# A change to a kernel

A Trainium2 kernel in raw Bass. Each change is traced through the code before it is run; then its result is given, and at the end why.

## The inputs

From the reference program:

~~~python
kernel_name = 'mk_metaformer_d1_conv_nchw128_r2_5d9802'
~~~

The reference program's inputs, by name, type and shape:

~~~text
x: float32 [4, 64, 32, 32]
L0_conv_wq: float32 [64, 64]
L0_conv_wk: float32 [64, 64]
L0_conv_wv: float32 [64, 64]
L0_conv_rel_x: float32 [4, 7]
L0_conv_rel_y: float32 [4, 7]
L0_ffn_ffn_w1: float32 [33, 19, 64, 256]
L0_ffn_ffn_b1: float32 [33, 19, 256]
L0_ffn_ffn_w2: float32 [33, 19, 256, 64]
L0_ffn_ffn_b2: float32 [33, 19, 64]
L0_ffn_wq: float32 [33, 19, 64, 64]
L0_ffn_wk: float32 [33, 19, 64, 64]
L0_ffn_wv: float32 [33, 19, 64, 64]
L0_ffn_wo: float32 [33, 19, 64, 64]
L0_ffn_attn_mask: bool [33, 19]
L0_ffn_ffn_mask: bool [33, 19]
~~~

## The kernel

This version passes the check below. Parts that the changes do not touch are left out, as marked.

~~~python
from contextlib import ExitStack
import concourse.bass as bass
from concourse import mybir
F32 = mybir.dt.float32
F32R = mybir.dt.float32r
I32 = mybir.dt.int32
U32 = mybir.dt.uint32
U8 = mybir.dt.uint8
ALU = mybir.AluOpType
ACT = mybir.ActivationFunctionType
X = mybir.AxisListType.X
P = 128
C = 64
HH, WW = 32, 32
NPOS = HH * WW
COLS = 2 * NPOS
KS, PAD = 7, 3
HP, WP = HH + 2 * PAD, WW + 2 * PAD
BR, BC = 8, 16
KR, KC = BR + KS - 1, BC + KS - 1
NKEY = KR * KC
NCH, CH = 3, 103
NPAIR = 16
XROW, YROW = 64, 96
TX, TY = 32 + KC - 1, 32 + KR - 1
NB, NOPS, HID = 33, 19, 256
NTILE = 16
NT = 2 * NTILE
# ... lines 29 to 37 stand in the diff
    with ExitStack() as ctx:
        def sb(name, shape, dt=F32):
            return ctx.enter_context(nc.sbuf_tensor(name, shape, dt))
        def sem(name):
            return ctx.enter_context(nc.semaphore(name))
# ... lines 43 to 49 stand in the diff
        wv_bd = sb("wv_bd", [P, P])
        rel_tab = sb("rel_tab", [C, TX + TY])
        tabs = sb("tabs", [P, (KC + KR) * 2 * 32])
        gx = tabs[:, 0:KC * 64].rearrange("p (s a r) -> p s a r", a=2, r=32)
        gy = tabs[:, KC * 64:(KC + KR) * 64].rearrange("p (s a r) -> p s a r", a=2, r=32)
# ... lines 55 to 58 left out
        x2 = sb("x2", [P, 2, HH, WW])
        xc = sb("xc", [P, COLS])
        sq = sb("sq", [P, COLS])
        h2 = sb("h2", [P, COLS])
# ... lines 63 to 91 left out
        pr = sb("pr", [P, 2, NPOS])
        w1d = sb("w1d", [P, HID])
        w1_hi = sb("w1_hi", [P, HID], F32R)
        w1_st = sb("w1_st", [P, HID], F32R)
        w2p = sb("w2p", [P, W2COLS])
# ... lines 97 to 104 stand in the diff
            info_read section_done ffn_done table_ready table_spilled table_loaded
            inv_ready aw_loaded fw_loaded fold_ready fold_a fold_d g_ready g_high g_low
            vo_ready vo_copied s_ready s_negmax s_exp s_rinv s_prob s_turned s_pt s_pv
# ... lines 108 to 114 stand in the diff
        readers = 5
        def routing(eng):
            name = eng.engine.name
            op, entry, step, cur, last, stride, am, fm, n_att, n_ffn, event = (
                eng.alloc_register(f"{name}_{k}")
# ... lines 120 to 124 left out
            def load_next():
                eng.wait_ge(S["table_loaded"], 16)
                eng.wait_ge(S["decided"], sections() + 1)
                eng.sem_inc(S["passed"], 1)
                eng.load(op, idx8[0:1, 0:1])
                at = (eng.snap(op, min_val=0, max_val=NOPS - 1) * (NB + 1)
                      + eng.snap(cur, min_val=0, max_val=NB))
                eng.load(entry, table[0:1, bass.ds(at, 1)])
                eng.sem_inc(S["info_read"], 1)
                eng.reg_alu(step, entry, 2, op=ALU.arith_shift_right)
                eng.reg_alu(am, entry, 1, op=ALU.bitwise_and)
                eng.reg_alu(fm, entry, 2, op=ALU.bitwise_and)
                eng.reg_add(cur, step, 1)
                eng.reg_alu(cur, cur, NB, op=ALU.min)
            def run_event(attention, feed_forward):
# ... lines 140 to 150 left out
                load_next()
            def run(attention, feed_forward):
                eng.reg_mov(last, step)
                with eng.Fori(step, NB, stride):
                    run_event(attention, feed_forward)
                    eng.reg_alu(stride, step, last, op=ALU.subtract)
                    eng.reg_mov(last, step)
# ... lines 158 to 165 stand in the diff
            for h in range(2):
                sp.dma_start(wqk[C * h:C * h + C, h, :], w_qk).then_inc(S["w_loaded"], 16)
            sp.dma_start(masks_xy[:], masks).then_inc(S["c_loaded"], 16)
            for b in range(4):
                sp.dma_start(k_aug[C:P, b, :, :], key_onehot).then_inc(S["c_loaded"], 16)
            sp.wait_ge(S["table_ready"], 1)
            sp.dma_start(next_steps, ahead_i[:]).then_inc(S["table_spilled"], 16)
            sp.wait_ge(S["table_spilled"], 16)
            sp.dma_start(table[:], next_steps.rearrange("p n -> (p n)").unsqueeze(0)
                         ).then_inc(S["table_loaded"], 16)
            def attention(a, f, ev, row):
                sp.wait_ge(S["fold_d"], a + 1)
                sp.dma_start(wa[:], attn_pack[bass.ds(row, 1)].rearrange("o c k d -> (o c) k d")
                             ).then_inc(S["aw_loaded"], 16)
            def feed_forward(a, f, ev, row):
                sp.wait_ge(S["ffn_done"], f + 1)
                for h in range(2):
                    sp.dma_start(w1d[C * h:C * h + C, :],
                                 ffn_w1[bass.ds(row, 1)].rearrange("o c k -> (o c) k")
                                 ).then_inc(S["fw_loaded"], 16)
                sp.dma_start(w2p[:], ffn_pack[bass.ds(row, 1)].rearrange("o p k -> (o p) k")
                             ).then_inc(S["fw_loaded"], 16)
            load_next, run, sections = routing(sp)
            load_next()
            run(attention, feed_forward)
            base = sp.snap(4 * sp.snap(sections()))
            for j in range(4):
                sp.wait_ge(S["summed"], base + j + 1)
                sp.sem_inc(S["passed"], 1)
                for h in range(2):
                    sp.dma_start(o_parts[j // 2][h][:, (j % 2) * 512:(j % 2) * 512 + 512],
                                 osum[C * h:C * h + C, j * 512:j * 512 + 512]).then_inc(S["stored"], 16)
            sp.wait_ge(S["stored"], 16 * 8)
        @block.gpsimd
        def _(pool):
            nc.gpsimd.memset(ones_c[:], 1.0)
            nc.gpsimd.memset(wqk[:], 0.0)
            nc.gpsimd.memset(wv_bd[:], 0.0).then_inc(S["w_zeroed"], 1)
# ... lines 204 to 210 left out
            nc.gpsimd.memset(vo_bd[:], 0.0).then_inc(S["zeroed"], 1)
            def stage(b2, hb, xb, p, early=False):
                if early:
                    if xb == 0:
                        pool.wait_ge(S["q_copied"], 8)
# ... lines 216 to 219 left out
                for h in range(2):
                    src = q_aug[:, bass.ds(2 * h + b2, 1), bass.ds(BR * hb, BR), BC * xb:BC * xb + BC]
                    ins = nc.gpsimd.tensor_tensor(
                        q_st[:, xb, h, :].rearrange("p (a r c) -> p a r c", a=1, c=BC), src,
                        ones_c[:].unsqueeze(2).unsqueeze(3).broadcast_to([P, 1, BR, BC]), ALU.mult)
# ... lines 225 to 227 left out
                src = v_pad[:, bass.ds(b2, 1), bass.ds(BR * hb, KR), BC * xb:BC * xb + KC]
                nc.gpsimd.tensor_tensor(
                    v_st[:, xb, 0:NKEY].rearrange("p (a r c) -> p a r c", a=1, c=KC), src,
                    ones_c[:].unsqueeze(2).unsqueeze(3).broadcast_to([P, 1, KR, KC]), ALU.mult
# ... lines 232 to 243 left out
            def add_up(j):
                s = slice(j * 512, j * 512 + 512)
                nc.gpsimd.tensor_tensor(osum[:, s], x2f[:, s], h2[:, s], ALU.add
                                        ).then_inc(S["summed"], 1)
            load_next, run, sections = routing(pool)
            load_next()
            for j in range(4):
                pool.wait_ge(S["normed"], 4 + j + 1)
# ... lines 252 to 258 left out
                for j in range(4):
                    pool.wait_ge(S["z_ready"], 4 * f + j + 1)
                    pool.sem_inc(S["passed"], 1)
                    add_up(j)
# ... lines 263 to 298 stand in the diff
                    mm.then_inc(S["tab_ready"], 1)
            for j in range(4):
                for h in range(2):
                    k = 2 * j + h
                    if k == 3:
                        pe.wait_ge(S["tab_copied"], 4)
                    if k > 3:
                        pe.wait_ge(S["v_copied"], k - 3)
                    nc.tensor.matmul(ps[:, QKBANK[k], :], wqk[:, h, :], h2[:, j * 512:j * 512 + 512],
                                     start=True, stop=True).then_inc(S["qk_ready"], 1)
            h4 = h2.rearrange("p (a h w) -> p a h w", a=2, w=WW)
            for w in range(WW):
                k, cols = w // 8, slice(w % 8 * 64, w % 8 * 64 + 64)
                if w % 8 == 0:
                    pe.wait_ge(S["q_copied"], QKBANK.index(BBANK[k]) + 1)
                    pe.wait_ge(S["k_copied"], QKBANK.index(BBANK[k]) + 1)
                nc.tensor.matmul(ps[0:C, BBANK[k], cols], gx[:, (-w) % KC, :, :].rearrange("p a r -> p (a r)"),
                                 h4[:, :, :, w], start=True, stop=True)
                mm = nc.tensor.matmul(ps[C:P, BBANK[k], cols],
                                      gy[:, (-w) % KR, :, :].rearrange("p a r -> p (a r)"),
                                      h4[:, :, w, :], start=True, stop=True)
                if w % 8 == 7:
                    mm.then_inc(S["bias_ready"], 1)
            def scores(b2, hb, xb, p, early=False):
# ... lines 323 to 325 left out
                for h in range(2):
                    mm = nc.tensor.matmul(
# ... lines 328 to 330 left out
                mm.then_inc(S["scores_ready"], 1)
            def turn_values(pp, p, first=False):
# ... lines 333 to 335 left out
                for c in range(NCH):
                    mm = nc.tensor.transpose(ps[0:CH, 6, c * P:c * P + P],
                                             v_st[:, pp, c * CH:c * CH + CH], eye[:])
                mm.then_inc(S["v_turned"], 1)
            def turn_probs(pp, p, first=False):
# ... lines 341 to 343 left out
                for h in range(2):
                    for c in range(NCH):
                        mm = nc.tensor.transpose(ps[0:CH, 4 + h, c * P:c * P + P],
                                                 prob[:, pp, h, c * CH:c * CH + CH], eye[:])
                mm.then_inc(S["probs_turned"], 1)
            def mix(pp, p, first=False):
                pe.wait_ge(S["pt_copied"], p + 1)
                pe.wait_ge(S["vk_copied"], p + 1)
                if not first:
                    pe.wait_ge(S["mixed"], p)
                for c in range(NCH):
                    for h in range(2):
                        mm = nc.tensor.matmul(ps[C * h:C * h + C, 7, 0:P],
                                              v_key[0:CH, pp, c, C * h:C * h + C],
# ... lines 358 to 364 stand in the diff
            turn_probs(0, 0, first=True)
            pe.wait_ge(S["bias_added"], 16)
            turn_values(0, 0, first=True)
            def rest_of_first(b2, hb):
# ... lines 369 to 376 left out
            with pe.Fori(2, 8) as r:
                b2 = pe.snap(r // 4)
                hb = pe.snap(r % 4)
                for xb in range(2):
                    p = 2 * r + xb - 2
                    turn_probs(xb, p)
# ... lines 383 to 399 stand in the diff
                pe.sem_inc(S["passed"], 1)
                for h in range(2):
                    nc.tensor.matmul(ps[C * h:C * h + C, 0, 0:C], wa[:, 0, :], wa[:, 1, :],
                                     start=True, stop=True)
                    mm = nc.tensor.matmul(ps[C * h:C * h + C, 1, 0:C], wa[:, 2, :], wa[:, 3, :],
                                          start=True, stop=True)
                mm.then_inc(S["fold_ready"], 1)
                base = pe.snap(NT * a)
                parts = pe.snap(16 * pe.snap(a + f))
                def queries(b2, c):
                    if (b2, c) == (1, 1):
                        pe.wait_ge(S["g_low"], 8 * a + 4)
                    s0 = b2 * NPOS + c * 512
                    nc.tensor.matmul(ps[:, GBANK[2 * b2 + c], :], qk_bd[:], h2[:, s0:s0 + 512],
                                     start=True, stop=True).then_inc(S["g_ready"], 1)
                def values(b2, chunks, bank):
                    for i, c in enumerate(chunks):
                        s0 = b2 * NPOS + c * P
                        mm = nc.tensor.matmul(ps[:, bank + i // 4, (i % 4) * P:(i % 4) * P + P],
                                              h2[:, s0:s0 + P], vo_bd[:], start=True, stop=True)
                    mm.then_inc(S["vo_ready"], 1)
                def tile_scores(n):
# ... lines 422 to 428 left out
                    for c in range(2):
                        for part in range(2):
                            mm = nc.tensor.matmul(ps[:, 2 * h + c, :], g_st[:, b2, h, q0:q0 + P],
                                                  h_st[:, b2, h, part, c * 512:c * 512 + 512],
                                                  start=(part == 0), stop=(part == 1))
                    mm.then_inc(S["s_ready"], 1)
                def tile_turn(n):
# ... lines 436 to 440 left out
                    for c in range(NKC):
                        mm = nc.tensor.transpose(ps[:, 4 + c // 4, (c % 4) * P:(c % 4) * P + P],
                                                 pr[:, n % 2, c * P:c * P + P], eye[:])
                    mm.then_inc(S["s_turned"], 1)
                def mix_chunk(k, c):
                    g, cols = k // 2, slice(k % 2 * 256, k % 2 * 256 + 256)
                    if c == 0:
# ... lines 448 to 452 left out
                        if k == 4:
                            pe.wait_ge(S["decided"], a + f + 2)
                        if k >= 4 and k % 2 == 0:
                            pe.wait_ge(S["a_stored"], 4 * a + g - 1)
                    for h in range(2):
                        mm = nc.tensor.matmul(ps[C * h:C * h + C, 7 - g % 2, cols],
# ... lines 459 to 461 left out
                    if k % 2 == 1 and c == NKC - 1:
                        mm.then_inc(S["s_pv"], 1)
# ... lines 464 to 471 left out
                for n in range(NT):
# ... lines 473 to 493 left out
                    if n == 14:
                        pe.wait_ge(S["a_stored"], 4 * a + 1)
                        turn_row(7)
                for c in range(NKC):
                    mix_chunk(NT // 4 - 1, c)
            def feed_forward(a, f, ev, row):
                pe.wait_ge(S["normed"], 8)
# ... lines 501 to 503 left out
                def up(t):
                    b2, s0 = t // 2, t % 2 * 512
                    for h in range(2):
# ... lines 507 to 510 left out
                        for c in range(2):
                            for part in range(2):
                                mm = nc.tensor.matmul(ps[:, 2 * h + c, :], w1_st[:, c * P:c * P + P],
                                                      h_st[:, b2, h, part, s0:s0 + 512],
                                                      start=(part == 0), stop=(part == 1))
                        mm.then_inc(S["hid_ready"], 1)
                def down(t):
                    pe.wait_ge(S["relu_act"], 8 * f + 2 * t + 2)
                    pe.wait_ge(S["relu_dve"], 8 * f + 2 * t + 2)
                    src = hid if t % 2 == 0 else hid2
                    for c in range(2):
                        for h in range(2):
                            mm = nc.tensor.matmul(ps[C * h:C * h + C, 4 + t % 3, :],
                                                  w2p[:, c * C:c * C + C], src[:, 2 * h + c, :],
                                                  start=(c == 0), stop=(c == 1))
                    mm.then_inc(S["hid_down"], 1)
# ... lines 527 to 533 left out
                turn_row(7)
                up(3)
                down(2)
                down(3)
            run(attention, feed_forward)
        @block.scalar
# ... lines 540 to 564 stand in the diff
                for tab, at, n in ((gx, 0, KC), (gy, TX, KR)):
                    src = ps[C * h:C * h + C, 7, at:at + 1]
                    shifted = bass.AP(tensor=src.tensor, offset=src.offset,
                                      ap=[list(src.ap[0]), [1, n], [1, 32]])
                    nc.scalar.copy(tab[C * h:C * h + C, :, h, :], shifted
                                   ).then_inc(S["tab_copied"], 1)
            for j in range(4):
                act.wait_ge(S["v_ready"], j + 1)
                r0 = PAD + 16 * (j % 2)
                nc.scalar.copy(v_pad[:, j // 2, r0:r0 + 16, PAD:PAD + WW],
                               ps[:, VBANK[j], :].rearrange("p (r w) -> p r w", w=WW)
                               ).then_inc(S["v_copied"], 1)
            for j in range(4):
                for h in range(2):
                    act.wait_ge(S["qk_ready"], 2 * j + h + 1)
                    nc.scalar.copy(q_aug[0:C, 2 * h + j // 2, 16 * (j % 2):16 * (j % 2) + 16, :],
                                   ps[0:C, QKBANK[2 * j + h], :].rearrange("p (r w) -> p r w", w=WW)
                                   ).then_inc(S["q_copied"], 1)
            def exps(pp, p, early=False):
# ... lines 584 to 586 left out
                for h in range(2):
                    ins = nc.scalar.activation(prob[:, pp, h, 0:NKEY], ps[:, 2 * pp + h, 0:NKEY],
                                               ACT.Exp, bias=negmax[:, pp, h:h + 1],
                                               accum_out=rowsum[:, pp, h:h + 1])
                ins.then_inc(S["exp_done"], 1)
            def copy_turned(pp, p, early=False):
                act.wait_ge(S["probs_turned"], p + 1)
                if not early:
                    act.wait_ge(S["pv_done"], p - 1)
                for h in range(2):
                    ins = nc.scalar.copy(prob_t[0:CH, pp, h, :, :],
                                         ps[0:CH, 4 + h, 0:NCH * P].rearrange("p (c q) -> p c q", c=NCH))
                ins.then_inc(S["pt_copied"], 1)
            exps(0, 0, early=True)
            exps(1, 1, early=True)
            for pp in range(2):
                copy_turned(pp, pp, early=True)
                exps(pp, pp + 2)
            with act.Fori(1, 7) as r:
# ... lines 606 to 615 stand in the diff
                nc.scalar.copy(h_st[rows, t // 2, h, 0, t % 2 * 512:t % 2 * 512 + 512],
                               h2[rows, t * 512:t * 512 + 512]).then_inc(S["high_low_act"], 1)
            def low(parts, t, h):
                act.wait_ge(S["high_low_dve"], parts + 4 * t + 2 + 2 * h)
                s = slice(t % 2 * 512, t % 2 * 512 + 512)
                nc.scalar.copy(h_st[C * (1 - h):C * (1 - h) + C, t // 2, h, 1, s],
                               h_f[C * h:C * h + C, t // 2, h, 1, s]).then_inc(S["high_low_act"], 1)
            load_next, run, sections = routing(act)
            load_next()
            for t in range(2):
                act.wait_ge(S["normed"], 4 + t + 1)
# ... lines 627 to 630 left out
            def attention(a, f, ev, row):
                base = act.snap(NT * a)
                parts = act.snap(16 * act.snap(a + f))
                def query_high(b2, c, h):
                    act.wait_ge(S["g_ready"], 4 * a + 2 * b2 + c + 1)
                    nc.scalar.copy(g_st[C * h:C * h + C, b2, h, c * 512:c * 512 + 512],
                                   ps[C * h:C * h + C, GBANK[2 * b2 + c], :]
                                   ).then_inc(S["g_high"], 1)
                def copy_values(i, b2, c0, bank, banks):
                    act.wait_ge(S["vo_ready"], 3 * a + i + 1)
                    nc.scalar.copy(vk[:, b2, c0:c0 + 4 * banks, :],
                                   ps[:, bank:bank + banks, :].rearrange("p b (c d) -> p (b c) d", c=4)
                                   ).then_inc(S["vo_copied"], 1)
# ... lines 644 to 659 left out
                copy_values(0, 0, 0, 4, 2)
# ... lines 661 to 663 left out
                between = {1: lambda: (query_high(0, 1, 0), query_high(0, 1, 1)),
# ... lines 665 to 667 left out
                           5: lambda: high(2, 1), 7: lambda: copy_values(1, 1, 0, 6, 1),
                           8: lambda: low(parts, 2, 0),
                           9: lambda: (copy_values(2, 1, 4, 6, 1), low(parts, 2, 1)),
# ... lines 671 to 676 left out
                for n in range(NT):
# ... lines 678 to 683 left out
                    nc.scalar.copy(prt[:, n // 8 % 2, n % 2, :, q0:q0 + P],
                                   ps[:, 4:6, :].rearrange("p b (c q) -> p (b c) q", c=4)
                                   ).then_inc(S["s_pt"], 1)
                    if n in between:
                        between[n]()
            def feed_forward(a, f, ev, row):
                act.wait_ge(S["normed"], 8)
                act.wait_ge(S["fw_loaded"], 48 * (f + 1))
                nc.scalar.copy(w1_st[0:C, :], w1d[0:C, :]).then_inc(S["w1_act"], 1)
# ... lines 693 to 713 left out
                    high(t, 0)
                    high(t, 1)
                    low(parts + 16, t, 0)
                    low(parts + 16, t, 1)
# ... lines 718 to 728 stand in the diff
                    steps[0] += 1
                    ins.then_inc(S["dve_step"], 1)
                    dve.wait_ge(S["dve_step"], steps[0])
                dve.wait_ge(S["m_loaded"], 48)
                step(nc.vector.memset(ahead[:], 4.0 * NB))
                step(nc.vector.tensor_copy(kinds[:], masks8[:]))
                step(nc.vector.scalar_tensor_tensor(kinds[:, 0, :], kinds[:, 1, :], 2.0, kinds[:, 0, :],
                                                    ALU.mult, ALU.add))
                step(nc.vector.tensor_scalar(kinds[:, 1, :], kinds[:, 0, :], 0.0, 4.0 * NB,
                                             ALU.is_equal, ALU.mult))
                step(nc.vector.tensor_tensor(kinds[:, 0, :], kinds[:, 0, :], iota[:], ALU.add))
                step(nc.vector.tensor_tensor(ahead[:, 0, 0:NB], kinds[:, 0, :], kinds[:, 1, :], ALU.max))
                by, at = 1, 0
                while by < NB:
                    step(nc.vector.tensor_tensor(ahead[:, 1 - at, 0:NB], ahead[:, at, 0:NB],
# ... lines 744 to 767 stand in the diff
                    dve.wait_ge(S["qk_ready"], 2 * j + h + 1)
                    r0 = PAD + 16 * (j % 2)
# ... lines 770 to 776 stand in the diff
                    at = C * by_row + 32 * h
                    if not by_row:
                        dst = q_aug[XROW:XROW + 32, 2 * h:2 * h + 2, :, 8 * k:8 * k + 8].rearrange(
                            "p a r w -> p w a r")
# ... lines 781 to 783 left out
                    nc.vector.tensor_tensor(
                        dst, ps[at:at + 32, BBANK[k], :].rearrange("p (w a r) -> p w a r", w=8, a=2),
                        masks_xy[at:at + 32, 8 * k:8 * k + 8].unsqueeze(2).unsqueeze(3)
# ... lines 787 to 789 left out
            def maxima(pp, p):
                dve.wait_ge(S["scores_ready"], p + 1)
                nc.vector.tensor_reduce(negmax[:, pp, :], ps[:, 2 * pp:2 * pp + 2, 0:NKEY], X, ALU.max,
                                        negate=True).then_inc(S["negmax_ready"], 1)
            def normalise(pp, p):
                dve.wait_ge(S["exp_done"], p + 1)
                nc.vector.reciprocal(rinv[:, pp, :], rowsum[:, pp, :]).then_inc(S["rinv_ready"], 1)
                dve.wait_ge(S["rinv_ready"], p + 1)
                for h in range(2):
                    ins = nc.vector.tensor_scalar(prob[:, pp, h, 0:NKEY], prob[:, pp, h, 0:NKEY],
                                                  rinv[:, pp, h:h + 1], None, ALU.mult)
                ins.then_inc(S["probs_ready"], 1)
            def copy_values(pp, p, early=False):
                dve.wait_ge(S["v_turned"], p + 1)
                if not early:
                    dve.wait_ge(S["pv_done"], p - 1)
                nc.vector.tensor_copy(v_key[0:CH, pp, :, :],
                                      ps[0:CH, 6, 0:NCH * P].rearrange("p (c d) -> p c d", c=NCH)
                                      ).then_inc(S["vk_copied"], 1)
            def add_mixed(b2, hb, xb, p):
                dve.wait_ge(S["pv_done"], p + 1)
                win = x2[:, bass.ds(b2, 1), bass.ds(BR * hb, BR), BC * xb:BC * xb + BC]
                nc.vector.tensor_tensor(win, win,
                                        ps[:, 7, 0:P].rearrange("p (a r c) -> p a r c", a=1, c=BC),
                                        ALU.add).then_inc(S["mixed"], 1)
# ... lines 815 to 817 left out
            normalise(0, 0)
            add_bias(2, 1)
            add_bias(3, 1)
            copy_values(0, 0, early=True)
            normalise(1, 1)
            maxima(0, 2)
            copy_values(1, 1, early=True)
            add_mixed(0, 0, 0, 0)
            normalise(0, 2)
            maxima(1, 3)
            copy_values(0, 2)
            add_mixed(0, 0, 1, 1)
            with dve.Fori(1, 7) as r:
                b2 = dve.snap(r // 4)
                hb = dve.snap(r % 4)
                for xb in range(2):
                    p = 2 * r + xb
                    normalise(1 - xb, p + 1)
# ... lines 836 to 846 stand in the diff
                    dve.wait_ge(S["info_read"], readers * ev + readers)
                dve.sem_inc(S["passed"], 1)
                nc.vector.max(top8[:], ps[0:1, bank, 0:NOPS]).then_inc(S["op_max"], 1)
                dve.wait_ge(S["op_max"], n + 1)
                dve.sem_inc(S["passed"], 1)
                nc.vector.max_index(idx8[:], top8[:], ps[0:1, bank, 0:NOPS]).then_inc(S["decided"], 1)
            def high_low(parts, t, h):
                rows = slice(C * h, C * h + C)
                s, cols = slice(t % 2 * 512, t % 2 * 512 + 512), slice(t * 512, t * 512 + 512)
                nc.vector.tensor_copy(h_st[C * (1 - h):C * (1 - h) + C, t // 2, h, 0, s],
                                      h2[rows, cols]).then_inc(S["high_low_dve"], 1)
                dve.wait_ge(S["high_low_act"], parts + 4 * t + 1 + h)
                nc.vector.tensor_tensor(h_st[rows, t // 2, h, 1, s], h2[rows, cols],
# ... lines 860 to 871 stand in the diff
            high_low(0, 1, 1)
            def attention(a, f, ev, row):
                base = dve.snap(NT * a)
                parts = dve.snap(16 * dve.snap(a + f))
                def query_low(b2, c, h):
                    dve.wait_ge(S["g_high"], 8 * a + 4 * b2 + 2 * c + h + 1)
                    s = slice(c * 512, c * 512 + 512)
                    nc.vector.tensor_tensor(g_st[C * (1 - h):C * (1 - h) + C, b2, h, s],
                                            ps[C * h:C * h + C, GBANK[2 * b2 + c], :],
                                            g_f[C * h:C * h + C, b2, h, s], ALU.subtract
# ... lines 882 to 888 left out
                def normalise(n):
                    dve.wait_ge(S["s_exp"], base + n + 1)
                    nc.vector.reciprocal(rinv[:, 0, n % 2:n % 2 + 1], rowsum[:, 0, n % 2:n % 2 + 1]
                                         ).then_inc(S["s_rinv"], 1)
                    dve.wait_ge(S["s_rinv"], base + n + 1)
                    nc.vector.tensor_scalar(pr[:, n % 2, :], pr[:, n % 2, :],
                                            rinv[:, 0, n % 2:n % 2 + 1], None, ALU.mult
                                            ).then_inc(S["s_prob"], 1)
                def store(g):
                    dve.wait_ge(S["s_pv"], 4 * a + g + 1)
                    dve.wait_ge(S["summed"], 4 * dve.snap(a + f) + g + 1)
                    nc.vector.tensor_copy(h2[:, g * 512:g * 512 + 512], ps[:, 7 - g % 2, :]
# ... lines 901 to 910 left out
                def next_high_low(t, h):
                    dve.wait_ge(S["a_stored"], 4 * a + t + 1)
                    high_low(parts + 16, t, h)
                between = {2: lambda: (query_low(0, 1, 0), query_low(0, 1, 1)),
                           3: lambda: (query_low(1, 0, 0), query_low(1, 0, 1)),
                           5: lambda: (query_low(1, 1, 0), query_low(1, 1, 1)),
                           7: lambda: high_low(parts, 2, 0), 8: lambda: high_low(parts, 2, 1),
                           11: lambda: high_low(parts, 3, 0), 12: lambda: high_low(parts, 3, 1),
                           13: lambda: store(0), 15: lambda: decide(a + f + 1, 7, ev),
# ... lines 920 to 923 left out
                for n in range(NT):
                    normalise(n)
                    if n + 2 < NT:
                        maxima(n + 2)
                    if n in between:
                        between[n]()
# ... lines 930 to 932 left out
            def feed_forward(a, f, ev, row):
# ... lines 934 to 936 left out
                nc.vector.tensor_tensor(w1_st[C:P, :], w1d[C:P, :], w1_hi[C:P, :].bitcast(F32),
                                        ALU.subtract).then_inc(S["w1_dve"], 1)
# ... lines 939 to 945 left out
                def store(t):
                    dve.wait_ge(S["hid_down"], 4 * f + t + 1)
                    dve.wait_ge(S["summed"], 4 * dve.snap(a + f) + t + 1)
                    nc.vector.tensor_scalar(h2[:, t * 512:t * 512 + 512], ps[:, 4 + t % 3, :],
                                            w2p[:, 2 * C + 2:2 * C + 3], None, ALU.add
                                            ).then_inc(S["z_ready"], 1)
                for t in range(4):
                    relu(t, 0)
                    if t < 2:
                        high_low(parts, t + 2, 0)
                    relu(t, 1)
                    if t < 2:
                        high_low(parts, t + 2, 1)
                    if t == 2:
                        decide(a + f + 1, 7, ev)
                    if t > 0:
                        store(t - 1)
                    if t >= 2:
                        dve.wait_ge(S["z_ready"], 4 * f + t - 1)
                        high_low(parts + 16, t - 2, 0)
                        high_low(parts + 16, t - 2, 1)
# ... lines 967 to 971 left out
def constants():
# ... lines 973 to 986 left out
    ident = np.eye(P, dtype=np.float32)
    mean_mat = np.zeros((P, P + 2 * 32), np.float32)
    spread_mat = np.zeros((P, 8, P), np.float32)
    for h in range(2):
        rows = slice(C * h, C * h + C)
        mean_mat[rows, rows] = 1.0 / C
        for slot in range(2):
            at = P + 32 * slot + 16 * slot + 8 * h
            mean_mat[rows, at:at + 8] = 1.0 / C
            for j in range(4):
                spread_mat[32 * j + 16 * slot + 8 * h, 2 * j + slot, rows] = 1.0
    iotas = np.tile(4.0 * np.arange(NB, dtype=np.float32), (NOPS, 1))
    return key_onehot, masks, ident, mean_mat, spread_mat, iotas
def kernel(x, L0_conv_wq, L0_conv_wk, L0_conv_wv, L0_conv_rel_x, L0_conv_rel_y,
# ... lines 1001 to 1010 left out
    for c in range(C):
        d = c % (2 * half)
        table, rel, period, length, at = ((0, rel_x, KC, TX, 0) if d < half else (1, rel_y, KR, TY, TX))
        for t in range(length):
            if t % period < KS:
                tables[c, at + t] = rel[d % half, t % period]
# ... lines 1017 to 1023 left out
    b2 = np.concatenate([flat(L0_ffn_ffn_b2)] * 2, axis=1)[:, :, None]
    ffn_pack = np.ascontiguousarray(np.concatenate([w2, b1, b2], axis=2))
    key_onehot, masks, ident, mean_mat, spread_mat, iotas = constants()
    arrays = {
# ... lines 1028 to 1032 left out
        "key_onehot": key_onehot, "masks": masks, "ident": ident, "mean_mat": mean_mat, "spread_mat": spread_mat,
# ... lines 1034 to 1047 left out
~~~

## The check

Each version is built for the chip and then run in the instruction-level simulator with its race detector on. The run must end, and the outputs must be finite and agree with the reference within bounds. A version can fail by a data race, a semaphore race, a deadlock, NaN or inf, wrong values, a read of memory that it has not written, or a refusal by the build. The simulator fills memory that was never written with NaN and refuses most reads of bytes that still belong to an earlier tile.

## Change 1, to the kernel above

~~~diff
--- before.py
+++ after.py
@@ -29,9 +29,9 @@
 NKC = NPOS // P
 SCALE = float(C) ** -0.5
 LN_C_EPS, LN_T_EPS = 1e-6, 1e-5
-VBANK, QKBANK = (4, 5, 6, 0), (1, 2, 3, 7, 4, 5, 6, 0)
+VBANK, QKBANK = (0, 1, 2, 3), (4, 5, 6, 7, 0, 1, 2, 3)
 GBANK = (2, 6, 7, 6)
-BBANK = (1, 4, 6, 7)
+BBANK = (4, 5, 6, 7)
 W2COLS = 2 * C + 2 + 1
 def build(nc, x, w_qk, w_q, w_v, bias_tables, key_onehot, masks, ident, mean_mat, spread_mat, iotas,
           attn_mask, ffn_mask, attn_pack, ffn_w1, ffn_pack, out):
@@ -43,7 +43,9 @@
         ps = ctx.enter_context(nc.psum_tensor("ps", [P, 8, 512], F32))
         eye = sb("eye", [P, P])
         mean_w = sb("mean_w", [P, P + 2 * 32])
-        spread_w = sb("spread_w", [P, 8, P])
+        centre_w = sb("centre_w", [P, P])
+        spread_w = sb("spread_w", [P, 2, P])
+        idle_in = sb("idle_in", [P, 512])
         masks_xy = sb("masks_xy", [P, WW])
         wqk = sb("wqk", [P, 2, P])
         wq_nat = sb("wq_nat", [C, C])
@@ -97,8 +99,8 @@
         hid = xc.rearrange("p (a b) -> p a b", a=4)
         hid2 = sq.rearrange("p (a b) -> p a b", a=4)
         next_steps = nc.dram_tensor("next_steps", (NOPS, NB + 1), I32, kind="Internal").ap()
-        names = """x_loaded w_loaded c_loaded m_loaded s_loaded zeroed w_zeroed eps_set mean_ready centered
-            squared var_ready std_ready normed tab_ready tab_copied qk_ready q_copied
+        names = """x0_loaded x1_loaded eye_loaded w_loaded c_loaded m_loaded mean_loaded s_loaded zeroed w_zeroed eps_set
+            idle_set centre_ready centred centre_copied squared var_ready std_ready normed tab_ready tab_copied qk_ready q_copied
             k_copied v_ready v_copied bias_ready bias_added q_staged v_staged scores_ready
             negmax_ready exp_done rinv_ready probs_ready probs_turned pt_copied v_turned
             vk_copied pv_done mixed spread_ready row_turned dve_step op_max decided passed
@@ -108,7 +110,7 @@
             a_stored w1_act w1_dve high_low_act high_low_dve hid_ready relu_act relu_dve
             hid_down z_ready summed stored""".split()
         S = {n: sem(n) for n in names}
-        x_half = [x[2 * h:2 * h + 2].rearrange("b c r w -> c b r w") for h in range(2)]
+        x_parts = [[x[2 * h + b2] for h in range(2)] for b2 in range(2)]
         o_parts = [[out[2 * h + b2].rearrange("c r w -> c (r w)") for h in range(2)] for b2 in range(2)]
         x2f = x2.rearrange("p a h w -> p (a h w)")
         block = ctx.enter_context(nc.Block())
@@ -158,8 +160,13 @@
             return load_next, run, sections
         @block.sync
         def _(sp):
-            sp.dma_start(x2[0:C], x_half[0]).then_inc(S["x_loaded"], 16)
-            sp.dma_start(mean_w[:], mean_mat).then_inc(S["x_loaded"], 16)
+            sp.dma_start(mean_w[:], mean_mat).then_inc(S["mean_loaded"], 16)
+            sp.dma_start(x2[0:C, 0], x_parts[0][0]).then_inc(S["x0_loaded"], 16)
+            sp.dma_start(x2[0:C, 1], x_parts[1][0]).then_inc(S["x1_loaded"], 16)
+            for r in range(2):
+                for odd in range(2):
+                    sp.dma_start(spread_w[C * r:C * r + C, odd, :],
+                                 spread_mat[C * r:C * r + C, 2 * (2 * r + odd), :]).then_inc(S["s_loaded"], 16)
             sp.wait_ge(S["w_zeroed"], 1)
             for h in range(2):
                 sp.dma_start(wv_bd[C * h:C * h + C, C * h:C * h + C], w_v).then_inc(S["w_loaded"], 16)
@@ -263,36 +270,50 @@
             run(attention, feed_forward)
         @block.tensor
         def _(pe):
-            def norm(src, k, between=None):
-                for j in range(4):
-                    nc.tensor.matmul(ps[:, j, :], mean_w[:, 0:P], src[:, j * 512:j * 512 + 512],
-                                     start=True, stop=True).then_inc(S["mean_ready"], 1)
-                for j in range(4):
-                    pe.wait_ge(S["squared"], 4 * k + j + 1)
-                    for slot in range(2):
-                        s0 = (2 * j + slot) * 256
-                        mm = nc.tensor.matmul(ps[32 * j:32 * j + 32, 4, 0:256],
-                                              mean_w[:, P + 32 * slot:P + 32 * slot + 32],
-                                              sq[:, s0:s0 + 256], start=(slot == 0), stop=(slot == 1))
+            def centre(j):
+                nc.tensor.matmul(ps[:, j, :], centre_w[:], x2f[:, j * 512:j * 512 + 512],
+                                 start=True, stop=True).then_inc(S["centred"], 1)
+            def variance(k, j):
+                pe.wait_ge(S["squared"], 4 * k + j + 1)
+                if j >= 2:
+                    pe.wait_ge(S["normed"], 4 * k + j - 1)
+                for s in range(4):
+                    mm = nc.tensor.matmul(ps[32 * s:32 * s + 32, 4 + 2 * (j % 2), 0:P], mean_w[:, P:P + 32],
+                                          sq[:, j * 512 + P * s:j * 512 + P * s + P], start=True, stop=True)
                 mm.then_inc(S["var_ready"], 1)
-                if between is not None:
-                    between()
-                pe.wait_ge(S["s_loaded"], 16)
-                pe.wait_ge(S["inv_ready"], k + 1)
-                for j in range(4):
-                    for slot in range(2):
-                        mm = nc.tensor.matmul(ps[:, j, 256 * slot:256 * slot + 256],
-                                              spread_w[:, 2 * j + slot, :], sq[:, 0:256],
-                                              start=True, stop=True)
-                    mm.then_inc(S["spread_ready"], 1)
-            pe.wait_ge(S["x_loaded"], 48)
-            norm(x2f, 0)
+            def spread(k, j):
+                pe.wait_ge(S["inv_ready"], 4 * k + j + 1)
+                for odd in range(2):
+                    for r in range(2):
+                        mm = nc.tensor.matmul(ps[:, 4 + 2 * (j % 2) + r, P * odd:P * odd + P],
+                                              spread_w[C * r:C * r + C, odd, :],
+                                              sq[C * r:C * r + C, j * 512:j * 512 + P], start=True, stop=True)
+                mm.then_inc(S["spread_ready"], 1)
+            pe.wait_ge(S["idle_set"], 1)
+            for i in range(5):
+                nc.tensor.matmul(ps[:, 7, :], idle_in[:, 0:P], idle_in[:], start=True, stop=True)
+            pe.wait_ge(S["centre_ready"], 1)
+            pe.wait_ge(S["x0_loaded"], 32)
+            centre(0)
+            centre(1)
+            variance(0, 0)
+            pe.wait_ge(S["x1_loaded"], 32)
+            centre(2)
+            variance(0, 1)
+            pe.wait_ge(S["s_loaded"], 64)
+            spread(0, 0)
+            centre(3)
+            spread(0, 1)
+            variance(0, 2)
+            variance(0, 3)
+            spread(0, 2)
+            spread(0, 3)
             pe.wait_ge(S["w_loaded"], 96)
             for j in range(4):
                 pe.wait_ge(S["normed"], j + 1)
                 nc.tensor.matmul(ps[:, VBANK[j], :], wv_bd[:], h2[:, j * 512:j * 512 + 512],
                                  start=True, stop=True).then_inc(S["v_ready"], 1)
-                if j == 0:
+                if j == 3:
                     for h in range(2):
                         mm = nc.tensor.matmul(ps[C * h:C * h + C, 7, 0:TX + TY], wq_nat[:], rel_tab[:],
                                               start=True, stop=True)
@@ -358,7 +379,7 @@
                                               prob_t[0:CH, pp, h, c, :],
                                               start=(c == 0), stop=(c == NCH - 1))
                 mm.then_inc(S["pv_done"], 1)
-            pe.wait_ge(S["c_loaded"], 16 * 6)
+            pe.wait_ge(S["c_loaded"], 16 * 5)
             scores(0, 0, 0, 0, early=True)
             scores(0, 0, 1, 1, early=True)
             pe.wait_ge(S["bias_added"], 12)
@@ -383,17 +404,30 @@
                     scores(b2, hb, xb, p + 2)
                     turn_values(1 - xb, p + 1)
                     mix(xb, p)
+            def turn_row(bank, src=h2):
+                nc.tensor.transpose(ps[0:1, bank, 0:P], src[:, 0:1], eye[:]).then_inc(S["row_turned"], 1)
             turn_probs(0, 14)
+            turn_row(1, x2f)
             turn_values(1, 15)
+            centre(0)
             mix(0, 14)
             turn_probs(1, 15)
+            pe.wait_ge(S["decided"], 1)
+            centre(1)
+            centre(2)
             mix(1, 15)
-            def turn_row(bank, src=h2):
-                nc.tensor.transpose(ps[0:1, bank, 0:P], src[:, 0:1], eye[:]).then_inc(S["row_turned"], 1)
+            variance(1, 0)
             pe.wait_ge(S["mixed"], NPAIR)
-            turn_row(7, x2f)
+            centre(3)
+            variance(1, 1)
+            spread(1, 0)
+            spread(1, 1)
+            variance(1, 2)
             load_next, run, sections = routing(pe)
-            norm(x2f, 1, between=load_next)
+            load_next()
+            variance(1, 3)
+            spread(1, 2)
+            spread(1, 3)
             def attention(a, f, ev, row):
                 pe.wait_ge(S["normed"], 8)
                 pe.wait_ge(S["aw_loaded"], 16 * (a + 1))
@@ -540,25 +574,33 @@
         def _(act):
             def load_table(func):
                 nc.scalar.activation(spare[:, 0:1], eps_c[:, 0:1], func)
-            def norm(k):
-                for j in range(4):
-                    act.wait_ge(S["centered"], 4 * k + j + 1)
-                    nc.scalar.activation(sq[:, j * 512:j * 512 + 512], xc[:, j * 512:j * 512 + 512],
-                                         ACT.Square).then_inc(S["squared"], 1)
-                act.wait_ge(S["var_ready"], k + 1)
-                nc.scalar.activation(sq[:, 0:256], ps[:, 4, 0:256], ACT.Sqrt,
+            def square(k, j):
+                act.wait_ge(S["centred"], 4 * k + j + 1)
+                nc.scalar.activation(sq[:, j * 512:j * 512 + 512], ps[:, j, :],
+                                     ACT.Square).then_inc(S["squared"], 1)
+                nc.scalar.copy(xc[:, j * 512:j * 512 + 512], ps[:, j, :]).then_inc(S["centre_copied"], 1)
+            def root(k, j):
+                act.wait_ge(S["var_ready"], 4 * k + j + 1)
+                nc.scalar.activation(sq[:, j * 512:j * 512 + P], ps[:, 4 + 2 * (j % 2), 0:P], ACT.Sqrt,
                                      bias=eps_c[:, k:k + 1]).then_inc(S["std_ready"], 1)
-            act.dma_start(x2[C:P], x_half[1]).then_inc(S["x_loaded"], 16)
-            act.dma_start(spread_w[:], spread_mat).then_inc(S["s_loaded"], 16)
+            act.dma_start(eye[:], ident).then_inc(S["eye_loaded"], 16)
+            act.dma_start(x2[C:P, 0], x_parts[0][1]).then_inc(S["x0_loaded"], 16)
+            act.dma_start(x2[C:P, 1], x_parts[1][1]).then_inc(S["x1_loaded"], 16)
             act.dma_start(wq_nat[:], w_q).then_inc(S["w_loaded"], 16)
             act.dma_start(rel_tab[:], bias_tables).then_inc(S["w_loaded"], 16)
             act.dma_start(masks8[:, 0, :], attn_mask).then_inc(S["m_loaded"], 16)
             act.dma_start(masks8[:, 1, :], ffn_mask).then_inc(S["m_loaded"], 16)
             act.dma_start(iota[:], iotas).then_inc(S["m_loaded"], 16)
-            act.dma_start(eye[:], ident).then_inc(S["c_loaded"], 16)
             act.wait_ge(S["eps_set"], 1)
             load_table(ACT.Sqrt)
-            norm(0)
+            square(0, 0)
+            square(0, 1)
+            root(0, 0)
+            square(0, 2)
+            root(0, 1)
+            square(0, 3)
+            root(0, 2)
+            root(0, 3)
             act.wait_ge(S["zeroed"], 1)
             for h in range(2):
                 act.wait_ge(S["tab_ready"], 1)
@@ -606,10 +648,17 @@
                 for pp in range(2):
                     copy_turned(pp, 2 * r + pp)
                     exps(pp, 2 * r + pp + 2)
-            for pp in range(2):
-                copy_turned(pp, 14 + pp)
+            copy_turned(0, 14)
             load_table(ACT.Sqrt)
-            norm(1)
+            copy_turned(1, 15)
+            square(1, 0)
+            square(1, 1)
+            square(1, 2)
+            root(1, 0)
+            root(1, 1)
+            square(1, 3)
+            root(1, 2)
+            root(1, 3)
             load_table(ACT.Exp)
             def high(t, h):
                 rows = slice(C * h, C * h + C)
@@ -718,11 +767,14 @@
             run(attention, feed_forward)
         @block.vector
         def _(dve):
+            nc.vector.memset(idle_in[:], 0.0).then_inc(S["idle_set"], 1)
             nc.vector.memset(eps_c[:, 0:1], LN_C_EPS)
             nc.vector.memset(eps_c[:, 1:2], LN_T_EPS).then_inc(S["eps_set"], 1)
             dve.sem_inc(S["fold_d"], 1)
             dve.sem_inc(S["ffn_done"], 1)
-            dve.wait_ge(S["x_loaded"], 48)
+            dve.wait_ge(S["mean_loaded"], 16)
+            dve.wait_ge(S["eye_loaded"], 16)
+            nc.vector.tensor_tensor(centre_w[:], eye[:], mean_w[:, 0:P], ALU.subtract).then_inc(S["centre_ready"], 1)
             def make_table():
                 steps = [0]
                 def step(ins):
@@ -744,24 +796,26 @@
                                                  ahead[:, at, by:by + NB], ALU.min))
                     by, at = 2 * by, 1 - at
                 nc.vector.tensor_copy(ahead_i[:], ahead[:, at, 0:NB + 1]).then_inc(S["table_ready"], 1)
-            def norm(src, k, between=None, after=None):
-                for j in range(4):
-                    s = slice(j * 512, j * 512 + 512)
-                    dve.wait_ge(S["mean_ready"], 4 * k + j + 1)
-                    nc.vector.tensor_tensor(xc[:, s], src[:, s], ps[:, j, :], ALU.subtract
-                                            ).then_inc(S["centered"], 1)
-                if between is not None:
-                    between()
-                dve.wait_ge(S["std_ready"], k + 1)
-                nc.vector.reciprocal(sq[:, 0:256], sq[:, 0:256]).then_inc(S["inv_ready"], 1)
-                for j in range(4):
-                    s = slice(j * 512, j * 512 + 512)
-                    dve.wait_ge(S["spread_ready"], 4 * k + j + 1)
-                    nc.vector.tensor_tensor(h2[:, s], xc[:, s], ps[:, j, :], ALU.mult
-                                            ).then_inc(S["normed"], 1)
-                    if after is not None:
-                        after(j)
-            norm(x2f, 0, make_table)
+            def inverse(k, j):
+                rstd = sq[:, j * 512:j * 512 + P]
+                dve.wait_ge(S["std_ready"], 4 * k + j + 1)
+                nc.vector.reciprocal(rstd, rstd).then_inc(S["inv_ready"], 1)
+            def scale(k, j):
+                at, bank = j * 512, 4 + 2 * (j % 2)
+                dve.wait_ge(S["centre_copied"], 4 * k + j + 1)
+                dve.wait_ge(S["spread_ready"], 4 * k + j + 1)
+                nc.vector.tensor_tensor(h2[:, at:at + 512].rearrange("p (b q) -> p b q", b=2),
+                                        xc[:, at:at + 512].rearrange("p (b q) -> p b q", b=2),
+                                        ps[:, bank:bank + 2, 0:256], ALU.mult).then_inc(S["normed"], 1)
+            inverse(0, 0)
+            inverse(0, 1)
+            scale(0, 0)
+            scale(0, 1)
+            inverse(0, 2)
+            inverse(0, 3)
+            scale(0, 2)
+            scale(0, 3)
+            make_table()
             dve.wait_ge(S["zeroed"], 1)
             for j in range(4):
                 for h in range(2):
@@ -770,7 +824,7 @@
                     nc.vector.tensor_copy(k_aug[0:C, 2 * h + j // 2, r0:r0 + 16, PAD:PAD + WW],
                                           ps[C:P, QKBANK[2 * j + h], :].rearrange("p (r w) -> p r w", w=WW)
                                           ).then_inc(S["k_copied"], 1)
-            dve.wait_ge(S["c_loaded"], 16 * 6)
+            dve.wait_ge(S["c_loaded"], 16 * 5)
             def add_bias(k, by_row):
                 dve.wait_ge(S["bias_ready"], k + 1)
                 for h in range(2):
@@ -836,11 +890,6 @@
                     maxima(xb, p + 2)
                     copy_values(1 - xb, p + 1)
                     add_mixed(b2, hb, xb, p)
-            normalise(1, 15)
-            copy_values(1, 15)
-            add_mixed(1, 3, 0, 14)
-            add_mixed(1, 3, 1, 15)
-            dve.wait_ge(S["mixed"], NPAIR)
             def decide(n, bank, ev=None):
                 dve.wait_ge(S["row_turned"], n + 1)
                 if ev is not None:
@@ -860,12 +909,25 @@
                                         h_f[rows, t // 2, h, 0, s], ALU.subtract
                                         ).then_inc(S["high_low_dve"], 1)
             def first_parts(j):
-                if j < 2:
-                    dve.wait_ge(S["normed"], 5)
-                    high_low(0, 0, j)
-            decide(0, 7)
+                dve.wait_ge(S["normed"], 5)
+                high_low(0, 0, j)
+            normalise(1, 15)
+            copy_values(1, 15)
+            add_mixed(1, 3, 0, 14)
+            decide(0, 1)
+            add_mixed(1, 3, 1, 15)
+            inverse(1, 0)
+            inverse(1, 1)
+            scale(1, 0)
+            scale(1, 1)
+            inverse(1, 2)
             load_next, run, sections = routing(dve)
-            norm(x2f, 1, between=load_next, after=first_parts)
+            load_next()
+            first_parts(0)
+            inverse(1, 3)
+            scale(1, 2)
+            scale(1, 3)
+            first_parts(1)
             dve.wait_ge(S["normed"], 8)
             dve.sem_inc(S["section_done"], 1)
             high_low(0, 1, 0)
~~~

### Trace

1. Hunks in order.
 - Constants: VBANK (0,1,2,3), QKBANK (4..7,0..3), BBANK (4..7).
 - SBUF: spread_w 8P to 2P; centre_w and idle_in added.
 - Semaphores: x_loaded, mean_ready and centered go; x0/x1/eye/mean_loaded, idle_set, centre_ready, centred and centre_copied come.
 - x_half becomes x_parts.
 - SP: mean, four x and spread loads.
 - PE: norm split into centre, variance and spread; tab matmul moves to j==3.
 - PE: c_loaded 5; tail interleaves the second norm with windows 14 and 15; first turn_row moves to bank 1.
 - ACT: square, root; eye load first; tail reordered.
 - DVE: idle memset, centre_w, inverse, scale; make_table later; c_loaded 5; tail reordered.

2. Loads. x0_loaded gets one DMA from SP and one from ACT: 32, as waited; x1 the same. s_loaded has 4 DMAs: 64. w_loaded still has six: 96. c_loaded is masks plus four one-hots: 80 = 16*5. `x_parts[b2][h]` is x[2h+b2], the old batch order. Is eye or mean_w read early on PE? DVE waits `mean_loaded` and `eye_loaded`, then increments centre_ready, which PE awaits before any centre, variance or transpose. SBUF per partition changes by -3072 + 512 + 2048 = -512 bytes.

3. Arithmetic. centre_w = eye - mean is symmetric, so centred = x - mean. variance for chunk s puts half h's mean square at partitions 32s+8h..+7; partitions 32s+16..31 get zero, since mean_w columns P+16..31 are zero, and root turns them into sqrt(eps), finite. spread_w[C*r.., odd] is spread_mat slice 2*(2r+odd), nonzero at row 32*(2r+odd)+8h, inside 64r..64r+63. Output goes to bank 4+2(j%2)+r, columns P*odd, i.e. chunk 2r+odd. scale views h2 as (b q) with q=256 against `ps[:, bank:bank+2, 0:256]`: chunk 2b+odd. They match. The scale instruction has one PSUM tensor input, which the Trainium skill's PSUM page allows.

4. Row tiles. spread uses K=64 at rows 0 and 64. The PSUM page says different row tiles may not write one bank at once. Here r=0 writes bank 4 or 6 and r=1 bank 5 or 7, so no bank is shared. Both operands start at C*r.

5. First norm, by hand. PE: centre 0,1 (centred 2); variance 0 awaits squared 1; centre 2; variance 1 awaits squared 2; spread 0 awaits inv 1; centre 3; spread 1 awaits inv 2; variance 2 awaits squared 3 and normed 1; variance 3 awaits squared 4 and normed 2. ACT: square 0, 1, root 0 (var 1), square 2 (centred 3), root 1 (var 2), square 3, root 2, root 3. DVE: inverse 0, 1, scale 0, 1, inverse 2, 3, scale 2, 3. Scale 0 needs spread 1, available before variance 2; no cycle.

6. Buffers in that norm. Does root overwrite sq while variance reads it? It waits var_ready j+1. Does spread 0 overwrite bank 4 before root reads it? inv_ready follows std_ready, which follows the read. Does variance 2 hit bank 4 while scale 0 reads it? `normed >= 4k + j - 1` is 1. Variance 3 and bank 6: 2. Banks 5 and 7 are covered by the same waits before spread 2 and 3. xc is guarded by centre_copied.

7. Projection banks. v matmul j into bank j waits normed j+1, after centre_copied j+1, so both ACT reads of bank j are done. tab into bank 7 follows the normed 4 wait. QK k=0..2 use banks 4..6, free at normed 4; k=3 uses bank 7 after tab_copied 4; k=4..7 use bank k-4 after v_copied k-3, exactly that bank's copy. ACT waits tab_ready before its v copies, and PE issues tab without waiting on v copies, so this does not lock.

8. Bias. BBANK[k] indexes give q_copied and k_copied 1,2,3,4, the owners of banks 4..7. turn_probs in banks 4,5 waits bias_added 12. The last two DVE calls printed are add_bias(2,1) and add_bias(3,1), of eight calls with two increments each; the first 12 thus cover k=0 and 1, now in banks 4 and 5. Bank 6 waits 16, and mix in bank 7 comes later.

9. Early scores write banks 0..3, last read by copies 5..8 of q and k. The stage before them waits `q_copied` 8. The waits of scores are left out. The old map had bank 0 at index 7, so the first scores call already had to follow copy 8 on both engines; the new map demands no later count.

10. Tail, PE. turn_probs(0,14) uses normalised prob, hence after exps of p=14 read banks 0,1. turn_row then writes bank 1, reading x2 column 0, written only by window 0; earlier mixes awaited mixed 13. centre(0) into bank 0 reads rows finished by p=3. Could centre(1) overwrite bank 1 under decide? `pe.wait_ge(S["decided"], 1)` stands before it. centre(2) uses bank 2, whose scores of p=15 were consumed before turn_probs(1,15), and needs windows 8..11; mix(0,14) awaited mixed 14. centre(3) follows mixed 16.

11. Tail, remaining banks. variance(1,0) in bank 4 comes after mix(1,15), which waits pt_copied 16; bank 6 is covered by vk_copied 16; bank 7 for spread(1,1) by mixed 16.

12. Tail deadlock. DVE: normalise 15, copy_values 15 (pv_done 14), add_mixed 14 (pv_done 15, given by mix(0,14) before the decided wait), decide (row_turned 1), add_mixed 15. PE passes decided, then mix(1,15). ACT: copy_turned(1,15) needs turn_probs(1,15), ahead of that wait. square(1,2) needs centred 7, before mix(1,15); root(1,0) needs var 5. Then scale(1,0), scale(1,1) give normed 6; variance(1,2) and (1,3) go through.

13. first_parts(0) precedes inverse(1,3). Its high_low waits high_low_act 1, from ACT's high(0,0), after root(1,3), which needs var_ready 8. variance(1,3) needs squared 8 and normed 6, both already given, plus PE's load_next with decided 1. So ACT reaches high(0,0) without DVE's inverse(1,3). first_parts(1) waits for 2, from high(0,1); the ACT loop lines are partly left out, but the DVE order of high_low calls is kept.

14. The removed DVE wait on mixed guarded DVE reads of x2 in the old norm; the new scale reads xc instead. Pool's x2 read waits normed 5 or more, behind spread(1,0), behind mixed 16. make_table comes later, but its readers wait table_loaded, and nothing before it waits on the table. DVE names called in the tail are defined above their calls.

15. Weighing. No fault found. The riskiest new access is centre(1) into bank 1 while decide reads the row there, closed by the wait on decided. Remaining doubt lies in omitted waits, mostly in scores and ACT's high loop. Expected: it passes.

Verdict before the run: it passes the check (chance of passing: 85 in 100).

### Result

The version passed the check. It also gave the right result on a Trainium2 chip.

## Why change 1 passed

A near version failed with a data race:

~~~text
PsumBankConflict: PSUM bank conflict (core 0): PE WRITE(ps) and the earlier DVE READ(ps) both use PSUM bank 4, partitions 0-31, and nothing orders them: the earlier instruction is DVE instruction #11 and engine PE is only synchronized with DVE instructions through #10.
Prior Instruction I-2684 : DVE TensorTensor wait:S[spread_ready]>=3 out=[dt.float32@h2_set+1024:[[2048, 128], [1, 512]]] in=[dt.float32@xc_set+1024:[[2048, 128], [1, 512]], dt.float32@ps_set+2048:[[4096, 128], [512, 2], [1, 256]]] op=AluOpType.mult  update:S[normed]++1
[cut]
~~~

From that version to this one:

~~~diff
--- before.py
+++ after.py
@@ -30,7 +30,7 @@
 SCALE = float(C) ** -0.5
 LN_C_EPS, LN_T_EPS = 1e-6, 1e-5
-VBANK, QKBANK = (4, 5, 6, 0), (1, 2, 3, 7, 4, 5, 6, 0)
+VBANK, QKBANK = (0, 1, 2, 3), (4, 5, 6, 7, 0, 1, 2, 3)
 GBANK = (2, 6, 7, 6)
-BBANK = (1, 4, 6, 7)
+BBANK = (4, 5, 6, 7)
 W2COLS = 2 * C + 2 + 1
 def build(nc, x, w_qk, w_q, w_v, bias_tables, key_onehot, masks, ident, mean_mat, spread_mat, iotas,
@@ -314,5 +314,5 @@
                 nc.tensor.matmul(ps[:, VBANK[j], :], wv_bd[:], h2[:, j * 512:j * 512 + 512],
                                  start=True, stop=True).then_inc(S["v_ready"], 1)
-                if j == 2:
+                if j == 3:
                     for h in range(2):
                         mm = nc.tensor.matmul(ps[C * h:C * h + C, 7, 0:TX + TY], wq_nat[:], rel_tab[:],
~~~

The easiest place to break is the hand-over from the first norm to the projections. `scale` reads `ps[:, bank:bank + 2, 0:256]`: banks 4 and 5 for even j, 6 and 7 for odd j. The value matmul for j=0 waits only for `normed` 1, while `scale(0, 2)` may still read banks 4 and 5.

`VBANK, QKBANK = (0, 1, 2, 3), (4, 5, 6, 7, 0, 1, 2, 3)` keeps it right. Value matmul j writes bank j, last read by ACT's square and copy; `scale` waited for `centre_copied` j+1 before raising `normed`. Banks 4 to 6 are reused only after `normed` 4, and `if j == 3:` holds the table matmul in bank 7 behind the same count.

The near version had VBANK[0] = 4. Its message names DVE #11, a multiply after `spread_ready` 3 reading two banks: `scale(0, 2)`. PE was synchronized through #10, which by count is `inverse(0, 3)`, awaited by `spread(0, 3)`. The PE writer is not named, but between `spread(0, 3)` and the wait for `normed` 3 only the j=0 value matmul writes bank 4. Its `j == 2` table matmul would likewise meet `scale(0, 3)` in bank 7 (not run alone).

The rule, in the message and on the PSUM page: two engines may not touch one bank and quadrant unordered.

The trace in hindsight. The forecast was right. Step 7 decided it: it ties value matmul j, into bank j, to `centre_copied` and puts bank 7 behind "the normed 4 wait"; in the near version the counts waited for did not cover the last reads of banks 4 and 7. Step 15 instead ranked `centre(1)` against `decide` as the riskiest access; that pair is ordered by the wait on `decided`, but it is not where the near version broke.

Step 1 miscounts SP's loads: SP issues two x loads and four spread loads, and ACT issues the other two x loads, as step 2 has it. Step 8 (the order of the first bias calls), step 9 (the waits of `scores`), step 10 (the waits of `turn_probs`) and step 13 (part of ACT's high loop) lean on left-out lines. The simulator pass settles those doubts for the checker, and the run on the chip gave the right result.

To carry over. When a single wait for a whole norm is split into per-chunk counts, check for each following PSUM write that the count it waits for covers the last read of that bank, including reads by later chunks that alternate over the same banks.
